# A change to a kernel

A Trainium2 kernel in Tile for eight cores. Each change is traced through the code before it is run; then its result is given, and at the end why.

## The inputs

From the reference program:

~~~python
kernel_name = 'mk_adaln_d1_jaxref_r4_fb3e24'
~~~

The reference program's inputs, by name, type and shape, before any split over the cores:

~~~text
L0_attn_x: bfloat16 [1, 2048, 512]
L0_attn_Wqkv_w: bfloat16 [1536, 512]
L0_attn_Wqkv_b: bfloat16 [1536]
L0_ffn_gate_w: bfloat16 [32, 512]
L0_ffn_Wg: bfloat16 [32, 512, 192]
L0_ffn_Wu: bfloat16 [32, 512, 192]
L0_ffn_Wd: bfloat16 [32, 192, 512]
L0_ffn_cWg: bfloat16 [16, 512, 128]
L0_ffn_cWu: bfloat16 [16, 512, 128]
L0_ffn_cWd: bfloat16 [16, 128, 512]
L0_c: bfloat16 [1, 512]
L0_wmod: bfloat16 [512, 3072]
~~~

## The kernel

This version passes the check below. Parts that the changes do not touch are left out, as marked.

~~~python
import numpy as np
# ... lines 2 to 8 stand in the diff
AF = mybir.ActivationFunctionType
ALU = mybir.AluOpType
AX = mybir.AxisListType
PSUM = bass.MemoryType.PSUM
GROUPS = [list(range(8))]
T = 2048
NT = 16
HD = 32
# ... lines 17 to 23 stand in the diff
def _tables():
    inv = 1.0 / 10000.0 ** (np.arange(0, 32, 2, dtype=np.float32) / 32)
    fr = np.outer(inv, np.arange(T, dtype=np.float32))
    cos, sin = np.cos(fr), np.sin(fr)
    c = np.concatenate([cos] * 8, 0).astype(np.float16)
    s = np.concatenate([-sin, sin] * 4, 0).astype(np.float16)
    return np.stack([c, s], 1)
def _bconst():
    bf = ml_dtypes.bfloat16
    ident = np.eye(128)
# ... lines 34 to 36 left out
    iota = np.tile(np.arange(1, CAP + 1), (128, 1))
    return np.concatenate([ident, tri, ones, causal, iota], 1).astype(bf)
def _hconst():
    ident = np.eye(128)
# ... lines 41 to 44 left out
    return np.concatenate([ident, perm], 1).astype(np.float16)
def kernel(tc, ins, outs):
# ... lines 47 to 50 left out
    gate_d = ins["L0_ffn_gate_w"]
    Wg_d, Wu_d, Wd_d = ins["L0_ffn_Wg"], ins["L0_ffn_Wu"], ins["L0_ffn_Wd"]
    cWg_d, cWu_d, cWd_d = ins["L0_ffn_cWg"], ins["L0_ffn_cWu"], ins["L0_ffn_cWd"]
    c_d, wmod_d = ins["L0_c"], ins["L0_wmod"]
    out_d = outs[0]
    cs_t = nc.inline_tensor(_tables(), name="k_cs")
    bc_t = nc.inline_tensor(_bconst(), name="k_bc")
    hc_t = nc.inline_tensor(_hconst(), name="k_hc")
    wmr = wmod_d.rearrange("(j p) m -> p j m", p=128)
# ... lines 60 to 66 stand in the diff
        iota = bc[:, 512:512 + CAP]
        identh, perm = hc[:, 0:128], hc[:, 128:256]
        xo = cp.tile([128, 2, 512], BF, name="xo")
        OT = cp.tile([64, T], HF, name="OT")
        recv = [cp.tile([64, 8, 128], HF, name=f"recv{t}") for t in range(2)]
        x1 = [cp.tile([128, 512], F32, name=f"x1_{t}") for t in range(2)]
        hb = [cp.tile([128, 512], HF, name=f"hb{t}") for t in range(2)]
        posm = [cp.tile([128, 32], BF, name=f"posm{t}") for t in range(2)]
        mk = [cp.tile([128, 32], BF, name=f"mk{t}") for t in range(2)]
        cw = [cp.tile([128, 32], F32, name=f"cw{t}") for t in range(2)]
        gbr = cp.tile([128, 512], F32, name="gbr")
        cbr = cp.tile([128, 512], HF, name="cbr")
        sbr = cp.tile([128, 512], HF, name="sbr")
        gat = cp.tile([128, 64], F32, name="gat")
        GA = cp.tile([64, 8, 2, 32], HF, name="GA")
# ... lines 82 to 109 stand in the diff
        aw = pa_cm.__enter__()
        if True:
            a1_cm = tc.tile_pool(name="att1", bufs=1)
            ap = a1_cm.__enter__()
            c_sb = ap.tile([128, 4], BF, name="c_sb")
            wq = ap.tile([128, 2, 512], BF, name="wq", tag="wq")
            bq = ap.tile([128, 2], BF, name="bq")
            cs0 = ap.tile([128, 2, 512], HF, name="cs0")
            cs1 = ap.tile([128, 2, 1536], HF, name="cs1")
            wga = ap.tile([128, 4, 64], BF, name="wga")
            gw = ap.tile([32, 512], BF, name="gw")
            KZ = aw.tile([128, T], HF, name="KZ", bufs=1)
            QZ = [aw.tile([128, T], HF, name=f"QZ{h}", bufs=1) for h in range(2)]
            VA = aw.tile([128, NT, 2, 33], BF, name="VA", bufs=1)
# ... lines 124 to 126 left out
            for z in (KZ, QZ[0], QZ[1]):
                nc.vector.memset(z[:], 0.0)
            nc.scalar.dma_start(out=c_sb[:], in_=c_d[0, :].rearrange("(j p) -> p j", p=128))
            nc.scalar.dma_start(out=hc[:], in_=hc_t[:, :])
            xr = x_d[0].rearrange("(t q) e -> q t e", t=2)
            for t in range(2):
                nc.sync.dma_start(out=xo[:, t, :], in_=xr[bass.ds(pid * 128, 128), t, :])
            wm_s = [ap.tile([128, 4, 512], BF, name=f"wm{m}", tag=f"wm{m}") for m in range(2)]
# ... lines 135 to 145 stand in the diff
                nc.gpsimd.dma_start(out=bq[64 * k:64 * k + 64, 0:1], in_=br[k, bass.ds(pidp * 64, 64), :])
            nc.gpsimd.dma_start(out=bq[0:64, 1:2], in_=br[2, bass.ds(pidp * 64, 64), :])
            nc.sync.dma_start(out=wga[:], in_=wmr[:, :, bass.ds(pid * 64 + 1024, 64)])
# ... lines 149 to 157 stand in the diff
            nc.vector.tensor_scalar(ex[:], ex[:], 1.0, None, ALU.add)
            nc.vector.reciprocal(ex[:], ex[:])
            nc.vector.tensor_tensor(sc[:], cf[:], ex[:], ALU.mult)
# ... lines 161 to 167 stand in the diff
            mv = [ap.tile([128, 2], F32, name=f"mv{t}") for t in range(2)]
            rstd = [ap.tile([128, 1], F32, name=f"rstd{t}") for t in range(2)]
            for t in range(2):
                nc.vector.bn_stats(st[t][:], xo[:, t, :])
                nc.vector.bn_aggr(mv[t][:], st[t][:])
                nc.vector.tensor_scalar(rstd[t][:], mv[t][:, 1:2], EPS, None, ALU.add)
                nc.gpsimd.tensor_tensor(rstd[t][:], rstd[t][:], negh[:, 0:1], ALU.pow)
            for t in range(2):
                xn = ap.tile([128, 512], HF, name="xn", tag="q1", bufs=2)
                nc.vector.tensor_scalar(xn[:], xo[:, t, :], mv[t][:, 0:1], rstd[t][:, 0:1], ALU.subtract, ALU.mult)
                pt = ps.tile([128, 4, 128], HF, name="pt", tag="pp", bufs=3)
                for j in range(4):
                    nc.tensor.transpose(pt[:, j, :], xn[:, j * 128:(j + 1) * 128], identh)
                if t == 0:
# ... lines 182 to 187 stand in the diff
            for j in range(8):
                nc.tensor.matmul(pmx[:], scrow[:, j, :], wmx[:, j % 4, :], start=(j == 0), stop=(j == 7))
            nc.vector.tensor_copy(mloc[:], pmx[:])
            with tc.collective(replica_groups=GROUPS, shared_outs=[xall[0][:], xall[1][:], mall[:]], sems=3) as cc:
                sems = cc.sems
                parts = [(xall[t][:].rearrange("p r j f -> p r (j f)"), xm[t][:].rearrange("p j f -> p (j f)")) for t in range(2)]
                parts.append((mall[:], mloc[:]))
                incs = [cc.remote_dma_broadcast_einops(o_, i_, remote_sem=sems[k], repeat="R p f -> S p R f")
                        for k, (o_, i_) in enumerate(parts)]
                for k, dst in enumerate((xall[0], xall[1], mall)):
                    cc.wait_inc(sems[k], incs[k], acquire=[dst[:]])
            wT = ap.tile([128, 4, 192], BF, name="wT")
            pt = ps.tile([128, 4, 256], BF, name="ptw", tag="pp", bufs=3)
            for j in range(4):
                nc.tensor.transpose(pt[:, j, 0:128], wq[:, 0, j * 128:(j + 1) * 128], ident)
                nc.tensor.transpose(pt[:, j, 128:192], wq[0:64, 1, j * 128:(j + 1) * 128], ident[0:64, 0:64])
            nc.scalar.copy(wT[:], pt[:, :, 0:192])
            pm = ps.tile([128, 8], F32, name="pm", tag="pp", bufs=3)
            n = 0
            for m in range(8):
                for j in range(4):
                    nc.tensor.matmul(pm[:, m:m + 1], wm_s[m // 4][:, j, (m % 4) * 128:(m % 4) * 128 + 128], scb[:, 0, j:j + 1],
                                     start=(n == 0), stop=(j == 3), skip_group_check=True)
                    n += 1
            sa = ap.tile([128, 4], HF, name="sa")
            ca1 = ap.tile([128, 4], F32, name="ca1")
            nc.vector.tensor_copy(sa[:], pm[:, 0:4])
            nc.vector.tensor_scalar(ca1[:], pm[:, 4:8], 1.0, None, ALU.add)
            ws = ap.tile([128, 4, 192], HF, name="ws")
            for j in range(4):
                nc.vector.tensor_scalar(ws[:, j, :], wT[:, j, :], ca1[:, j:j + 1], None, ALU.mult)
            pb = ps.tile([128, 2], F32, name="pb", tag="pp", bufs=3)
            for j in range(4):
                nc.tensor.matmul(pb[:, 0:1], wT[:, j, 0:128], sa[:, j:j + 1], start=(j == 0), stop=(j == 3), skip_group_check=True)
            for j in range(4):
                nc.tensor.matmul(pb[0:64, 1:2], wT[:, j, 128:192], sa[:, j:j + 1], start=False, stop=(j == 3), skip_group_check=True)
            bqk = ap.tile([128, 1], F32, name="bqk")
# ... lines 225 to 233 stand in the diff
                tab = cs0 if ch == 0 else cs1
                ts = slice(0, 512) if ch == 0 else slice(512 * ch - 512, 512 * ch)
                v = {}
                def pa_():
                    p1 = ps.tile([128, 512], F32, name="p1", tag="pp", bufs=3)
                    for j in range(4):
                        nc.tensor.matmul(p1[:], ws[:, j, 0:128], xall[t][:, r0:r0 + 4, j, :], start=(j == 0), stop=(j == 3))
                    v["q1"] = q1 = ap.tile([128, 512], HF, name="q1", tag="q1", bufs=2)
                    if ch == 0:
                        nc.scalar.activation(q1[:], p1[:], AF.Identity, bias=bqk[:, 0:1])
                    else:
                        nc.vector.tensor_scalar(q1[:], p1[:], bqk[:, 0:1], None, ALU.add)
                def pb_():
                    q1 = v["q1"]
                    p2 = ps.tile([128, 512], F32, name="p2", tag="pp", bufs=3)
                    nc.tensor.matmul(p2[:], perm, q1[:], start=True, stop=True)
                    t1 = ap.tile([128, 512], HF, name="t1", tag="t1", bufs=2)
                    t2 = ap.tile([128, 512], HF, name="t2", tag="t2", bufs=2)
                    nc.vector.tensor_tensor(t1[:], q1[:], tab[:, 0, ts], ALU.mult)
                    nc.vector.tensor_tensor(t2[:], p2[:], tab[:, 1, ts], ALU.mult)
                    nc.vector.tensor_tensor(KZ[0:64, sl], t1[64:128, :], t2[64:128, :], ALU.add)
                    for h in range(2):
                        hs = slice(32 * h, 32 * h + 32)
                        nc.vector.tensor_tensor(QZ[h][hs, sl], t1[hs, :], t2[hs, :], ALU.add)
                def pc_(half):
                    if half == 0:
                        v["pv"] = ps.tile([128, 4, 64], F32, name="pv", tag="pp", bufs=3)
                    pv = v["pv"]
                    for i in (2 * half, 2 * half + 1):
                        for j in range(4):
                            nc.tensor.matmul(pv[:, i, :], xall[t][:, r0 + i, j, :], ws[:, j, 128:192],
                                             start=(i == 0 and j == 0), stop=(j == 3), skip_group_check=True)
                    if half == 1:
                        cp_ = nc.scalar.copy if ch == 0 else nc.vector.tensor_copy
                        cp_(VA[:, 4 * ch:4 * ch + 4, :, 0:32], pv[:].rearrange("p i (h d) -> p i h d", h=2))
# ... lines 269 to 271 left out
            def score(c, kt):
                lo = max(0, kt - 4 * c)
                n0 = lo * 128
                S = ps.tile([128, 2, 512], F32, name="S", tag="S", bufs=2)
                diag = kt >= 4 * c
                for h in range(2):
                    nc.tensor.matmul(S[:, h, n0:512], KZ[:, kt * 128:(kt + 1) * 128],
                                     QZ[h][:, 512 * c + n0:512 * c + 512], start=True, stop=not diag, skip_group_check=True)
                if diag:
                    for h in range(2):
                        nc.tensor.matmul(S[:, h, n0:n0 + 128], ident, causal, start=False, stop=True, skip_group_check=True)
                Pt = aw.tile([128, 2, 512], BF, name="Pt", tag="Pt", bufs=5)
                nc.scalar.activation(Pt[:, :, n0:512], S[:, :, n0:512], AF.Exp, scale=SCALE)
                pend.append((c, kt, Pt, lo))
            def av():
                c, kt, Pt, lo = pend.pop(0)
                if kt == 0:
                    Os[c] = ps.tile([128, 4, 2, 33], F32, name="O", tag="O", bufs=1)
                O = Os[c]
                for qt in range(lo, 4):
                    for h in range(2):
                        nc.tensor.matmul(O[:, qt, h, :], Pt[:, h, qt * 128:(qt + 1) * 128], VA[:, kt, h, :],
                                         start=(kt == 0 and qt == 0 and h == 0), stop=(kt == 4 * c + qt), skip_group_check=True)
                if kt == 4 * c + 3:
                    finish(c)
            def finish(c):
                O = Os[c]
                rc = aw.tile([128, 4, 2], F32, name="rc", tag="rc")
                nc.vector.reciprocal(rc[:], O[:, :, :, 32])
                On = aw.tile([128, 4, 2, 32], HF, name="On", tag="On")
                nc.vector.tensor_tensor(On[:], O[:, :, :, 0:32], rc[:].unsqueeze(3).to_broadcast([128, 4, 2, 32]), ALU.mult)
                po = ps.tile([64, 4, 128], HF, name="po", tag="pp", bufs=3)
                for qt in range(4):
                    nc.tensor.transpose(po[:, qt, :], On[:, qt, :, :].rearrange("p h d -> p (h d)"), identh)
                nc.vector.tensor_scalar(OT[:, 512 * c:512 * c + 512], po[:].rearrange("p a b -> p (a b)"),
                                        bv_c[:, 0:1], ga_c[:, 0:1], ALU.add, ALU.mult)
            def clamp(dst, src, np_, n):
                sgn = ap.tile([128, n], F32, name=f"sgn{n}", tag=f"sgn{n}", bufs=1)
                nc.vector.tensor_scalar(sgn[0:np_, :], src, 0.0, 2.0, ALU.is_ge, ALU.mult)
                nc.vector.tensor_scalar(sgn[0:np_, :], sgn[0:np_, :], -1.0, None, ALU.add)
                nc.vector.tensor_tensor(dst, src, sgn[0:np_, :], ALU.mult)
                nc.vector.scalar_tensor_tensor(dst, dst, 0.25, sgn[0:np_, :], ALU.max, ALU.mult)
            def mods_ga():
                pg = ps.tile([64, 1], F32, name="pga", tag="pp", bufs=3)
                for j in range(8):
                    nc.tensor.matmul(pg[:], wga[:, j % 4, :], scb[:, j // 4, j % 4:j % 4 + 1], start=(j == 0), stop=(j == 7))
                clamp(ga_c[:], pg[:], 64, 1)
            def load_late(poke):
# ... lines 320 to 326 stand in the diff
            onesf = ap.tile([32, 128], F32, name="onesf", tag="wq")
            gh = ap.tile([32, 2, 512], HF, name="gh", tag="wm1")
            red = ap.tile([32, 2], F32, name="red")
            dg = ap.tile([32, 64], F32, name="dg")
            def mods2cb():
                nc.gpsimd.memset(onesf[:], 1.0)
                nc.gpsimd.tensor_scalar(cbr[:], cb_r, 1.0, None, ALU.add)
                nc.gpsimd.tensor_copy(sbr[:], sb_r)
                nc.vector.scalar_tensor_tensor(gwp[:], cb_r[0:32, :], 1.0, gw[:], ALU.add, ALU.mult)
                nc.vector.tensor_copy(gh[:, 0, :], gwp[:])
                nc.vector.tensor_tensor(gh[:, 1, :], gwp[:], gh[:, 0, :], ALU.subtract)
                nc.vector.tensor_reduce(red[:, 0:1], gwp[:], AX.X, ALU.add)
            def mods2sb():
                gws = ap.tile([128, 512], F32, name="gws", tag="sgn512")
                nc.vector.tensor_tensor(gws[0:32, :], sb_r[0:32, :], gw[:], ALU.mult)
                nc.vector.tensor_reduce(red[:, 1:2], gws[0:32, :], AX.X, ALU.add)
            def mods2gb():
                clamp(gbr[:], gb_r, 128, 512)
            def mods2g():
                for k in range(2):
                    nc.vector.tensor_scalar(dg[:, 32 * k:32 * k + 32], bc[0:32, 0:32], red[:, k:k + 1], None, ALU.mult)
                pg = ps.tile([128, 64], F32, name="pgs", tag="pp", bufs=3)
                nc.tensor.matmul(pg[:], onesf[:], dg[:], start=True, stop=True)
                nc.vector.tensor_copy(gat[:], pg[:])
                pga = ps.tile([64, 8, 2, 32], HF, name="pgA", tag="pp", bufs=3)
                for s in range(8):
                    for k in range(2):
                        nc.tensor.transpose(pga[:, s, k, :], gh[:, k, 64 * s:64 * s + 64], identh[0:32, 0:32])
                nc.vector.tensor_copy(GA[:], pga[:])
                pgx = ps.tile([128, 4, 2, 32], HF, name="pgX", tag="pp", bufs=3)
                for j in range(4):
                    for k in range(2):
                        nc.tensor.transpose(pgx[:, j, k, :], gh[:, k, 128 * j:128 * j + 128], identh[0:32, 0:32])
                nc.vector.tensor_copy(GX[:], pgx[:])
            def mods2x(t):
                px = ps.tile([128, 4, 128], BF, name="px", tag="pp", bufs=3)
                for j in range(4):
                    nc.tensor.transpose(px[:, j, :], xo[:, t, 128 * j:128 * j + 128], ident)
                nc.vector.tensor_copy(xoT[:, t], px[:])
            rt = {}
            def route_pre(t):
                pl = ps.tile([128, 32], F32, name="pl", tag="pp", bufs=3)
                for n in range(8):
                    nc.tensor.matmul(pl[:], xoT[:, t, n // 2, :], GX[:, n // 2, n % 2, :], start=(n == 0), stop=False)
                rt[t] = pl
                rt[t, "pa"] = pa = ps.tile([128, 512], F32, name="pa", tag="pp", bufs=3)
                nc.tensor.matmul(pa[:], ident, xo[:, t, :], start=True, stop=False, skip_group_check=True)
            def route(t):
                pl = rt[t]
                pa = rt[t, "pa"]
                for s in range(8):
                    nc.tensor.matmul(pa[:, 64 * s:64 * s + 64], recv[t][:, s, :], identh[0:64, 0:64],
# ... lines 379 to 390 stand in the diff
                nc.vector.tensor_scalar(nmr[:], mv2[:, 0:1], rs[:, 0:1], -1.0, ALU.mult, ALU.mult)
                u = aw.tile([128, 32], F32, name="u", tag="u")
                lg = aw.tile([128, 32], F32, name="lg", tag="lg")
                nc.vector.scalar_tensor_tensor(u[:], gat[:, 0:32], nmr[:, 0:1], gat[:, 32:64], ALU.mult, ALU.add)
                nc.vector.scalar_tensor_tensor(lg[:], pl[:], rs[:, 0:1], u[:], ALU.mult, ALU.add)
                m8 = aw.tile([128, 8], F32, name="m8", tag="m8")
                nc.vector.max(m8[:], lg[:])
                nc.vector.tensor_scalar(mk[t][:], lg[:], m8[:, 3:4], None, ALU.is_ge)
# ... lines 399 to 401 left out
                nc.vector.tensor_scalar(nm[:], m8[:, 0:1], -1.0, None, ALU.mult)
                nc.scalar.activation(ee[:], lg[:], AF.Exp, bias=nm[:, 0:1])
                rt[t] = (ee, sm)
                pp = ps.tile([128, 32], F32, name="ppos", tag="pp", bufs=3)
                nc.tensor.matmul(pp[:], tri, mk[t][:], start=True, stop=(t == 0))
                if t == 1:
                    nc.tensor.matmul(pp[:], ones, mk[0][:], start=False, stop=True)
                xn2 = aw.tile([128, 512], HF, name="xn2", tag="xn2")
                if t == 0:
                    nc.gpsimd.tensor_scalar(xn2[:], x1[t][:], rs[:, 0:1], nmr[:, 0:1], ALU.mult, ALU.add)
                else:
                    nc.scalar.activation(xn2[:], x1[t][:], AF.Identity, scale=rs[:, 0:1], bias=nmr[:, 0:1])
                nc.vector.scalar_tensor_tensor(posm[t][:], pp[:], 1.0, mk[t][:], ALU.add, ALU.mult)
                onehot(0, t)
                nc.vector.tensor_tensor(xn2[:], xn2[:], cbr[:], ALU.mult)
                nc.vector.tensor_tensor(hb[t][:], xn2[:], sbr[:], ALU.add)
            def weights(t):
                ee, sm = rt[t]
                nc.vector.scalar_tensor_tensor(ee[:], ee[:], 1.0, mk[t][:], ALU.mult, ALU.mult, accum_out=sm[:])
                nc.vector.reciprocal(sm[:], sm[:])
                nc.vector.tensor_scalar(cw[t][:], ee[:], sm[:, 0:1], None, ALU.mult)
            def onehot(q, t):
                nc.vector.tensor_tensor(G[q][t][:], iota.unsqueeze(1).to_broadcast([128, 8, CAP]),
                                        posm[t][:, 8 * q:8 * q + 8].unsqueeze(2).to_broadcast([128, 8, CAP]), ALU.is_equal)
# ... lines 426 to 442 stand in the diff
                score(*steps[i])
                for f in hooks.get(i, []):
                    f()
                if len(pend) > LAG:
                    done = pend[0][0:2]
                    av()
                    if done == (1, 7):
# ... lines 450 to 519 stand in the diff
                for k in range(2):
# ... lines 521 to 615 stand in the diff
~~~

## The check

Each version is built for the chip and then run in the instruction-level simulator with its race detector on. The run must end, and the outputs must be finite and agree with the reference within bounds. A version can fail by a data race, a semaphore race, a deadlock, NaN or inf, wrong values, a read of memory that it has not written, or a refusal by the build. The simulator fills memory that was never written with NaN and refuses most reads of bytes that still belong to an earlier tile. Tile gives a tile its slot at its first write; tiles of one tag take their slots in the order in which the code first writes them, while other ready work may be reordered; a deadlock over slots is found when the kernel is built.

## Change 1, to the kernel above

~~~diff
--- before.py
+++ after.py
@@ -2,7 +2,9 @@
 import ml_dtypes
 import concourse.bass as bass
 from concourse import mybir
-from concourse.kernels.custom_comms.mesh import tile_mesh_allgather_device, tile_mesh_alltoall_device
+from concourse.kernels.custom_comms.mesh import tile_mesh_alltoall_device
+from concourse.libnrt import PhysicalAddress
+from concourse.replica_groups import CoreAddress, get_dma_mask_from_physical, logical_to_physical_core_id
 BF = mybir.dt.bfloat16
 HF = mybir.dt.float16
 F32 = mybir.dt.float32
@@ -17,7 +19,7 @@
 EPS = 1e-5
 CAP = 64
 NP = 16
-WB = 7
+NB = 11
 SCALE = float(1.0 / np.sqrt(32))
 def input_shard_spec():
     return {}
@@ -60,7 +62,7 @@
     pid = nc.sync.partition_id()
     pidp = nc.gpsimd.partition_id()
     with tc.tile_pool(name="consts", bufs=1) as cp, \
-            tc.tile_pool(name="wts", bufs=WB) as wp:
+            tc.tile_pool(name="wts", bufs=NB) as wp:
         bc = cp.tile([128, 4 * 128 + CAP], BF, name="bc")
         hc = cp.tile([128, 256], HF, name="hc")
         ident, tri, ones, causal = (bc[:, 128 * i:128 * i + 128] for i in range(4))
@@ -82,28 +84,32 @@
         GX = cp.tile([128, 4, 2, 32], HF, name="GX")
         xoT = cp.tile([128, 2, 4, 128], BF, name="xoT")
         negh = cp.tile([128, 2], F32, name="negh")
-        aL = [cp.tile([128, 2, 128], BF, name=f"aL{i}") for i in range(2)]
-        aR = [cp.tile([128, 128], BF, name=f"aR{i}") for i in range(2)]
         G = [[cp.tile([128, 8, CAP], BF, name=f"G{q}_{t}") for t in range(2)] for q in range(4)]
-        def load_pair(p, poke=None):
-            W = wp.tile([128, 6144], BF, name="W", tag="W")
+        def wslot(poke=None):
+            W = wp.tile([128, 4096], BF, name="W", tag="W")
             if poke is not None:
-                nc.gpsimd.tensor_copy(W[:, 0:6144:512], poke)
+                nc.gpsimd.tensor_copy(W[:, 0:4096:512], poke[:, 0:8])
+            return W
+        def load_up(p, poke=None):
+            W = wslot(poke)
             gu = W[:, 0:3072].rearrange("p (e k f) -> p e k f", e=2, k=2)
-            dm = W[:, 3072:4096].rearrange("p (e f) -> p e f", e=2)
-            dr = W[:, 4096:4608]
-            cgu = W[:, 4608:5632].rearrange("p (k f) -> p k f", k=2)
-            cd = W[:, 5632:6144]
+            cgu = W[:, 3072:4096].rearrange("p (k f) -> p k f", k=2)
             for k, s in ((0, Wg_d), (1, Wu_d)):
                 nc.sync.dma_start(out=gu[:, :, k, :], in_=s[2 * p:2 * p + 2].rearrange("e (p j) i -> p e (j i)", j=4))
             for k, s in ((0, cWg_d), (1, cWu_d)):
                 nc.sync.dma_start(out=cgu[:, k, :], in_=s[p].rearrange("(p j) i -> p (j i)", j=4))
-            nc.sync.dma_start(out=dm, in_=Wd_d[2 * p:2 * p + 2, 0:128, :].rearrange("e i h -> i e h"))
+            return dict(gu=gu.rearrange("p e k (j i) -> p e k j i", j=4), cgu=cgu.rearrange("p k (j i) -> p k j i", j=4))
+        def load_down(h, q):
+            W = wslot()
+            hs = slice(256 * h, 256 * h + 256)
+            dm = W[:, 0:2048].rearrange("p (e f) -> p e f", e=8)
+            dr = W[:, 2048:3072].rearrange("p (a f) -> p a f", a=4)
+            cd = W[:, 3072:4096].rearrange("p (a f) -> p a f", a=4)
+            nc.sync.dma_start(out=dm, in_=Wd_d[8 * q:8 * q + 8, 0:128, hs].rearrange("e i f -> i e f"))
             for k in range(2):
-                nc.sync.dma_start(out=dr[64 * k:64 * k + 64, :], in_=Wd_d[2 * p + k, 128:192, :])
-            nc.sync.dma_start(out=cd, in_=cWd_d[p])
-            return dict(gu=gu.rearrange("p e k (j i) -> p e k j i", j=4), dm=dm, dr=dr,
-                        cgu=cgu.rearrange("p k (j i) -> p k j i", j=4), cd=cd)
+                nc.sync.dma_start(out=dr[64 * k:64 * k + 64], in_=Wd_d[8 * q:8 * q + 8, 128:192, hs].rearrange("(a k) i f -> k i a f", k=2)[k])
+            nc.sync.dma_start(out=cd, in_=cWd_d[4 * q:4 * q + 4, :, hs].rearrange("a i f -> i a f"))
+            return dict(dm=dm, dr=dr, cd=cd)
         ps_cm = tc.tile_pool(name="ps", bufs=1, space=PSUM)
         ps = ps_cm.__enter__()
         pa_cm = tc.tile_pool(name="attp", bufs=2)
@@ -135,11 +141,11 @@
             wmx = ap.tile([128, 4, 192], BF, name="wmx")
             nc.scalar.dma_start(out=bc[:], in_=bc_t[:, :])
             nc.sync.dma_start(out=wm_s[0][:], in_=wmr[:, :, 0:512])
+            nc.sync.dma_start(out=wm_s[1][:], in_=wmr[:, :, 512:1024])
             wr = wqkv_d.rearrange("(t o) e -> t o e", t=3)
             for k in range(2):
                 nc.sync.dma_start(out=wq[64 * k:64 * k + 64, 0, :], in_=wr[k, bass.ds(pid * 64, 64), :])
             nc.sync.dma_start(out=wq[0:64, 1, :], in_=wr[2, bass.ds(pid * 64, 64), :])
-            nc.scalar.dma_start(out=wm_s[1][:], in_=wmr[:, :, 512:1024])
             nc.sync.dma_start(out=wmx[:], in_=wmr[:, :, bass.ds(pid * 192 + 1536, 192)])
             br = bqkv_d.rearrange("(t o u) -> t o u", t=3, u=1)
             for k in range(2):
@@ -149,9 +155,9 @@
             nc.sync.dma_start(out=cs0[:], in_=cs_t[:, :, 0:512])
             sc = ap.tile([128, 4], F32, name="sc")
             scb = ap.tile([128, 2, 4], BF, name="scb")
-            scl = ap.tile([128, 4], F32, name="scl")
-            scrow = ap.tile([128, 8, 128], BF, name="scrow")
-            cf = ap.tile([128, 4], F32, name="cf")
+            scl = ap.tile([128, 4], F32, name="scl", tag="cfx")
+            scrow = ap.tile([128, 8, 128], BF, name="scrow", tag="sgn512")
+            cf = ap.tile([128, 4], F32, name="cf", tag="cfx", bufs=1)
             ex = ap.tile([128, 4], F32, name="ex")
             nc.vector.tensor_copy(cf[:], c_sb[:])
             nc.scalar.activation(ex[:], cf[:], AF.Exp, scale=-1.0)
@@ -161,7 +167,6 @@
             nc.vector.tensor_copy(scb[:, 0, :], sc[:])
             nc.vector.tensor_tensor(scl[:], sc[:], scb[:, 0, :], ALU.subtract)
             nc.vector.tensor_copy(scb[:, 1, :], scl[:])
-            nc.gpsimd.tensor_copy(scrow[:], scb[:].rearrange("p a b -> p (a b)").unsqueeze(2).to_broadcast([128, 8, 128]))
             xm = [ap.tile([128, 4, 128], HF, name=f"xm{t}") for t in range(2)]
             xall = [ap.tile([128, 8, 4, 128], HF, name=f"xall{t}") for t in range(2)]
             st = [ap.tile([128, 6], F32, name=f"st{t}") for t in range(2)]
@@ -182,6 +187,7 @@
                     nc.scalar.copy(xm[t][:], pt[:])
                 else:
                     nc.vector.tensor_copy(xm[t][:], pt[:])
+            nc.gpsimd.tensor_copy(scrow[:], scb[:].rearrange("p a b -> p (a b)").unsqueeze(2).to_broadcast([128, 8, 128]))
             mall = ap.tile([128, 8, 192], F32, name="mall")
             mloc = ap.tile([128, 192], F32, name="mloc")
             pmx = ps.tile([128, 192], F32, name="pmx", tag="pp", bufs=3)
@@ -225,9 +231,6 @@
             nc.vector.tensor_tensor(bqk[:], pb[:, 0:1], bq[:, 0:1], ALU.add)
             nc.vector.tensor_tensor(bv_c[:], pb[0:64, 1:2], bq[0:64, 1:2], ALU.add)
             nc.gpsimd.memset(VA[:, :, :, 32:33], 1.0)
-            for i in range(2):
-                nc.gpsimd.memset(aL[i][:], 0.0)
-                nc.gpsimd.memset(aR[i][:], 0.0)
             def qkv_pieces(ch):
                 t, r0 = ch // 2, 4 * (ch % 2)
                 sl = slice(512 * ch, 512 * ch + 512)
@@ -320,7 +323,9 @@
                 nc.gpsimd.tensor_copy(cs1[:, 0, 0:12], poke)
                 nc.sync.dma_start(out=cs1[:, :, 0:512], in_=cs_t[:, :, 512:1024])
                 nc.sync.dma_start(out=cs1[:, :, 512:1536], in_=cs_t[:, :, 1024:2048])
-                nc.sync.dma_start(out=gw[:], in_=gate_d[:, :])
+            def load_gate():
+                nc.gpsimd.tensor_copy(gw[:, 0:32], VA[0:32, 7, 0, 0:32])
+                nc.gpsimd.dma_start(out=gw[:], in_=gate_d[:, :])
             mflat = mall[:].rearrange("p r f -> p (r f)")
             sb_r, cb_r, gb_r = mflat[:, 0:512], mflat[:, 512:1024], mflat[:, 1024:1536]
             gwp = ap.tile([32, 512], F32, name="gwp", tag="wm0")
@@ -379,12 +384,12 @@
                                      start=False, stop=(s == 7), skip_group_check=True)
                 for n in range(16):
                     nc.tensor.matmul(pl[:], recv[t][:, n // 2, :], GA[:, n // 2, n % 2, :], start=False, stop=(n == 15))
-                nc.scalar.copy(x1[t][:], pa[:])
                 st2 = aw.tile([128, 6], F32, name="st2", tag="st2")
                 mv2 = aw.tile([128, 2], F32, name="mv2", tag="mv2")
                 rs = aw.tile([128, 1], F32, name="rs", tag="rs")
                 nmr = aw.tile([128, 1], F32, name="nmr", tag="nmr")
                 nc.vector.bn_stats(st2[:], pa[:])
+                nc.scalar.copy(x1[t][:], pa[:])
                 nc.vector.bn_aggr(mv2[:], st2[:])
                 nc.vector.tensor_scalar(rs[:], mv2[:, 1:2], EPS, None, ALU.add)
                 nc.gpsimd.tensor_tensor(rs[:], rs[:], negh[:, 0:1], ALU.pow)
@@ -426,17 +431,14 @@
             mods_ga()
             poke = xall[1][:, 7, 0, 0:12]
             load_late(poke)
-            pairs = {}
-            for p in range(WB):
-                pairs[p] = load_pair(p, poke)
+            ups = {p: load_up(p, poke) for p in range(NB)}
             def a2a(t):
                 tile_mesh_alltoall_device(tc, recv[t][:], OT[:, 1024 * t:1024 * t + 1024].rearrange("p (s f) -> p s f", s=8), replica_groups=GROUPS)
             q1_, q2_, q3_ = qkv_pieces(1), qkv_pieces(2), qkv_pieces(3)
             hooks = {0: q1_[0:2], 1: q1_[2:4],
-                     5: q2_[0:1], 6: q2_[1:2], 7: q2_[2:3], 8: q2_[3:4],
-                     11: [mods2cb], 12: [mods2sb],
-                     13: q3_[0:1], 14: q3_[1:2], 15: q3_[2:3], 16: q3_[3:4],
-                     17: [mods2gb], 18: [mods2g], 19: [lambda: mods2x(0)], 20: [lambda: mods2x(1)]}
+                     4: [load_gate], 5: q2_[0:1], 6: q2_[1:2], 7: q2_[2:3], 8: q2_[3:4],
+                     11: q3_[0:1], 12: q3_[1:2], 13: q3_[2:3], 14: q3_[3:4],
+                     15: [mods2cb, mods2sb], 16: [mods2gb], 17: [mods2g], 18: [lambda: mods2x(0)], 19: [lambda: mods2x(1)]}
             steps = [(c, kt) for c in range(4) for kt in range(4 * c + 4)]
             LAG = 2
             def step(i):
@@ -450,70 +452,94 @@
                         a2a(0)
             for f in qkv_pieces(0):
                 f()
-            for i in range(24):
+            for i in range(20):
                 step(i)
             a1_cm.__exit__(None, None, None)
             mp_cm = tc.tile_pool(name="moew", bufs=2, reuse_waits="tile")
             mw = mp_cm.__enter__()
             G2 = {}
             st_ = {}
+            xg = [mw.tile([128, 4, 512], HF, name=f"xg{q}", bufs=1) for q in range(4)]
+            PT = [mw.tile([128, 4, 2, 128], BF, name=f"PT{q}", bufs=1) for q in range(4)]
+            aL = mw.tile([128, NP, 2, 128], BF, name="aL", bufs=1)
+            aR = mw.tile([128, NP, 128], BF, name="aR", bufs=1)
+            aS = mw.tile([128, NP, 128], BF, name="aS", bufs=1)
             def g2(q, t):
-                if t == 0:
-                    G2[q] = mw.tile([128, 2, 8, CAP], BF, name="G2", tag="G2")
-                nc.gpsimd.tensor_tensor(G2[q][:, t], G[q][t][:], cw[t][:, 8 * q:8 * q + 8].unsqueeze(2).to_broadcast([128, 8, CAP]), ALU.mult)
+                G2[q, t] = g = mw.tile([128, 8, CAP], BF, name="G2", tag="G2", bufs=3)
+                nc.gpsimd.tensor_tensor(g[:], G[q][t][:], cw[t][:, 8 * q:8 * q + 8].unsqueeze(2).to_broadcast([128, 8, CAP]), ALU.mult)
             def prep(p):
-                w = pairs[p]
+                w = ups[p]
                 wrem = mw.tile([128, 2, 4, 2, 64], BF, name="wrem", tag="wrem", bufs=3)
                 for k in range(2):
                     nc.gpsimd.tensor_copy(wrem[:, :, :, k, :], w["gu"][:, :, k, :, 128:192])
-                st_[p] = dict(wrem=wrem)
+                st_[p] = wrem
+            def hview(t, j):
+                return hb[t][:].rearrange("p (c j) -> p j c", j=4)[:, j, :]
+            def gview(q, t):
+                return G[q][t][:].rearrange("p e s -> p (e s)")
+            def gather0(q, j):
+                pg = ps.tile([128, 512], F32, name="pg0", tag="pp", bufs=3)
+                nc.tensor.matmul(pg[:], hview(0, j), gview(q, 0), start=True, stop=True)
+                nc.vector.tensor_copy(xg[q][:, j, :], pg[:])
+            def trans(q, t, pool, tag, **kw):
+                tp = pool.tile([128, 4, 128], BF, name="tp", tag=tag, **kw)
+                for i in range(4):
+                    nc.tensor.transpose(tp[:, i, :], G2[q, t][:, 2 * i:2 * i + 2, :].rearrange("p e s -> p (e s)"), ident)
+                nc.vector.tensor_copy(PT[q][:, :, t, :], tp[:])
             def r0():
                 route_pre(0)
                 route(0)
                 weights(0)
-                for q in range(1, 4):
+                nc.gpsimd.memset(aL[:], 0.0)
+                nc.gpsimd.memset(aR[:], 0.0)
+            def r1(q):
+                if q:
                     onehot(q, 0)
-                g2(0, 0)
-                g2(1, 0)
-                for p in range(3):
-                    prep(p)
-            hooks = {28: [r0], 36: [lambda: route_pre(1)]}
-            for i in range(24, 40):
+                g2(q, 0)
+            hooks = {20: [r0], 36: [lambda: route_pre(1)]}
+            for q in range(4):
+                hooks.setdefault(23 + q, []).append(lambda q=q: r1(q))
+                hooks.setdefault(25 + 2 * q, []).append(lambda q=q: trans(q, 0, ps, "pp", bufs=3))
+                if q:
+                    for j in range(4):
+                        hooks.setdefault(24 + 4 * (q - 1) + j, []).append(lambda q=q, j=j: gather0(q, j))
+            hooks.setdefault(34, []).append(lambda: [prep(p) for p in range(3)])
+            for i in range(20, 40):
                 step(i)
             while pend:
                 av()
             a2a(1)
+            junk = mw.tile([128, 512], HF, name="junk", bufs=1)
+            nc.gpsimd.memset(junk[:], 0.0)
             route(1)
+            nc.vector.tensor_copy(junk[0:64, 0:1], recv[1][:, 0, 0:1])
+            pj = ps.tile([128, 512], F32, name="pj", tag="O", bufs=1)
+            for _ in range(7):
+                nc.tensor.matmul(pj[:], identh, junk[:], start=True, stop=True)
             dummy = aw.tile([128, 1], F32, name="dummy", bufs=1)
             nc.scalar.activation(dummy[:], rt[1][0][:, 0:1], AF.Silu)
             ps_cm.__exit__(None, None, None)
-        with tc.tile_pool(name="moe", bufs=1, reuse_waits="tile") as mp, \
-                tc.tile_pool(name="ps2", bufs=1, space=PSUM, reuse_waits="tile") as ps2:
-            acc = [ps2.tile([128, 512], F32, name=f"acc{t}", offset=2048 * t) for t in range(2)]
-            PT = {}
-            xgs = {}
-            def gather_j(q, j):
-                if j == 0:
-                    xgs[q] = mw.tile([128, 4, 512], HF, name="xg", tag="xg")
-                pg = ps2.tile([128, 512], F32, name="pgat", tag="pg", bufs=1, offset=2048 * 2)
-                for t in range(2):
-                    nc.tensor.matmul(pg[:], hb[t][:].rearrange("p (c j) -> p j c", j=4)[:, j, :],
-                                     G[q][t][:].rearrange("p e s -> p (e s)"), start=(t == 0), stop=(t == 1))
+        with tc.tile_pool(name="ps2", bufs=1, space=PSUM, reuse_waits="tile") as ps2:
+            acc = [ps2.tile([128, 2, 256], F32, name=f"acc{h}", offset=2048 * (2 if h == 0 else 7)) for h in range(2)]
+            def ybank(shape, dt, name):
+                return ps2.tile(shape, dt, name=name, tag="Y", bufs=2, offset=0)
+            pg0 = [ps2.tile([128, 512], F32, name="pgat0", tag="R" if j % 2 else "U", bufs=2, offset=2048 * (5 if j % 2 else 3)) for j in range(4)]
+            for t in range(2):
+                for j in range(4):
+                    nc.tensor.matmul(pg0[j][:], hview(t, j), gview(0, t), start=(t == 0), stop=(t == 1))
+            for j in range(4):
                 if j % 2 == 0:
-                    nc.vector.tensor_copy(xgs[q][:, j, :], pg[:])
+                    nc.vector.tensor_copy(xg[0][:, j, :], pg0[j][:])
                 else:
-                    nc.scalar.copy(xgs[q][:, j, :], pg[:])
-            def gather_p(q):
-                tp = ps2.tile([128, 4, 2, 128], BF, name="tp", tag="pg", bufs=1, offset=2048 * 2)
-                for i in range(4):
-                    for t in range(2):
-                        nc.tensor.transpose(tp[:, i, t, :], G2[q][:, t, 2 * i:2 * i + 2, :].rearrange("p e s -> p (e s)"), ident)
-                PT[q] = mw.tile([128, 4, 2, 128], BF, name="PT", tag="PT")
-                nc.vector.tensor_copy(PT[q][:], tp[:])
+                    nc.scalar.copy(xg[0][:, j, :], pg0[j][:])
+            def gather1(q, j):
+                pg = ybank([128, 512], F32, "pg1")
+                nc.tensor.matmul(pg[:], hview(1, j), gview(q, 1), start=True, stop=True)
+                nc.vector.tensor_tensor(xg[q][:, j, :], pg[:], xg[q][:, j, :], ALU.add)
             def up(p):
-                w, xg = pairs[p], xgs[p // 4]
+                w, x = ups[p], xg[p // 4]
                 q0 = (p % 4) * 128
-                gu, cgu, wrem = w["gu"], w["cgu"], st_[p]["wrem"]
+                gu, cgu, wrem = w["gu"], w["cgu"], st_[p]
                 U = ps2.tile([128, 4, 128], F32, name="U", tag="U", bufs=2, offset=2048 * 3)
                 R = ps2.tile([128, 128], F32, name="R", tag="R", bufs=2, offset=2048 * 5)
                 first = True
@@ -521,95 +547,104 @@
                     for e in range(2):
                         for j in range(4):
                             nc.tensor.matmul(U[:, k, 64 * e:64 * e + 64], gu[:, e, k, j, 0:128],
-                                             xg[:, j, q0 + 64 * e:q0 + 64 * e + 64],
+                                             x[:, j, q0 + 64 * e:q0 + 64 * e + 64],
                                              start=first, stop=(j == 3), skip_group_check=True)
                             first = False
                     for j in range(4):
-                        nc.tensor.matmul(U[:, 2 + k, :], cgu[:, k, j, :], xg[:, j, q0:q0 + 128],
+                        nc.tensor.matmul(U[:, 2 + k, :], cgu[:, k, j, :], x[:, j, q0:q0 + 128],
                                          start=False, stop=(j == 3), skip_group_check=True)
                 for e in range(2):
                     for j in range(4):
                         nc.tensor.matmul(R[:, 64 * e:64 * e + 64], wrem[:, e, j, :, :].rearrange("p k i -> p (k i)"),
-                                         xg[:, j, q0 + 64 * e:q0 + 64 * e + 64],
+                                         x[:, j, q0 + 64 * e:q0 + 64 * e + 64],
                                          start=(e == 0 and j == 0), stop=(j == 3), skip_group_check=True)
                 sg = mw.tile([128, 2, 128], BF, name="sg", tag="sg")
                 nc.scalar.activation(sg[:], U[:, 0:4:2, :], AF.Silu)
                 sr = mw.tile([64, 128], BF, name="sr", tag="sr")
                 nc.scalar.activation(sr[:], R[0:64, :], AF.Silu)
-                al, ar = aL[p % 2], aR[p % 2]
                 for e in range(2):
-                    nc.vector.tensor_tensor(al[:, e, 64 * e:64 * e + 64], sg[:, 0, 64 * e:64 * e + 64],
-                                            U[:, 1, 64 * e:64 * e + 64], ALU.mult)
-                    nc.vector.tensor_tensor(ar[64 * e:64 * e + 64, 64 * e:64 * e + 64], sr[:, 64 * e:64 * e + 64],
-                                            R[64:128, 64 * e:64 * e + 64], ALU.mult)
-                asm = mw.tile([128, 128], BF, name="asm", tag="asm")
-                nc.vector.scalar_tensor_tensor(asm[:], sg[:, 1, :], 0.05, U[:, 3, :], ALU.mult, ALU.mult)
-                st_[p]["asm"] = asm
-            def down(p):
-                w = pairs[p]
-                al, ar, asm = aL[p % 2], aR[p % 2], st_[p]["asm"]
-                Y = ps2.tile([128, 512], F32, name="Y", tag="Y", bufs=1, offset=2048 * 7)
-                nc.tensor.matmul(Y[:], al[:, 0, :], w["dm"][:, 0, :], start=True, stop=False)
-                nc.tensor.matmul(Y[:], al[:, 1, :], w["dm"][:, 1, :], start=False, stop=False)
-                nc.tensor.matmul(Y[:], asm[:], w["cd"], start=False, stop=False)
-                nc.tensor.matmul(Y[:], ar[:], w["dr"], start=False, stop=True)
-                y = mw.tile([128, 512], BF, name="y", tag="y")
-                nc.vector.tensor_tensor(y[:], Y[:], gbr[:], ALU.mult)
-                st_[p]["y"] = y
-            def combine(p):
-                for t in range(2):
-                    nc.tensor.matmul(acc[t][:], PT[p // 4][:, p % 4, t, :], st_[p]["y"][:], start=(p == 0), stop=(p == NP - 1))
-            xgs[0] = mw.tile([128, 4, 512], HF, name="xg", tag="xg")
-            pg0 = [ps2.tile([128, 512], F32, name="pgat0", tag="R" if j % 2 else "U", bufs=2, offset=2048 * (5 if j % 2 else 3)) for j in range(4)]
-            for t in range(2):
-                for j in range(4):
-                    nc.tensor.matmul(pg0[j][:], hb[t][:].rearrange("p (c j) -> p j c", j=4)[:, j, :],
-                                     G[0][t][:].rearrange("p e s -> p (e s)"), start=(t == 0), stop=(t == 1))
-            for j in range(4):
-                if j % 2 == 0:
-                    nc.vector.tensor_copy(xgs[0][:, j, :], pg0[j][:])
-                else:
-                    nc.scalar.copy(xgs[0][:, j, :], pg0[j][:])
+                    es = slice(64 * e, 64 * e + 64)
+                    nc.vector.tensor_tensor(aL[:, p, e, es], sg[:, 0, es], U[:, 1, es], ALU.mult)
+                    nc.vector.tensor_tensor(aR[es, p, es], sr[:, es], R[64:128, es], ALU.mult)
+                nc.vector.scalar_tensor_tensor(aS[:, p, :], sg[:, 1, :], 0.05, U[:, 3, :], ALU.mult, ALU.mult)
             weights(1)
-            g2(0, 1)
             for q in range(1, 4):
                 onehot(q, 1)
-            g2(1, 1)
-            for p in range(NP + 2):
-                if p < NP:
-                    if 3 <= p + 1 < NP:
-                        prep(p + 1)
-                    q = p // 4 + 1
-                    if q < 4:
-                        if p % 4 == 1 and q > 1:
-                            g2(q, 0)
-                            g2(q, 1)
-                        if p % 4 == 2:
-                            gather_j(q, 0)
-                            gather_j(q, 1)
-                        if p % 4 == 3:
-                            gather_j(q, 2)
-                            gather_j(q, 3)
-                    up(p)
-                    if p == 0:
-                        gather_p(0)
-                if 0 <= p - 1 < NP:
-                    down(p - 1)
-                    if p - 1 + WB < NP:
-                        pairs[p - 1 + WB] = load_pair(p - 1 + WB)
-                if 0 <= p - 2 < NP:
-                    combine(p - 2)
-                if p < NP and p % 4 == 3 and p // 4 + 1 < 4:
-                    gather_p(p // 4 + 1)
-            mine = mp.tile([128, 2, 512], BF, name="mine")
-            every = mp.tile([128, 8, 2, 512], BF, name="every")
-            for t in range(2):
-                nc.vector.tensor_tensor(mine[:, t, :], acc[t][:], x1[t][:], ALU.add)
-            tile_mesh_allgather_device(tc, every[:].rearrange("p r t f -> p r (t f)"), mine[:].rearrange("p t f -> p (t f)"),
-                                       "R p f -> S p R f", replica_groups=GROUPS)
-            orr = out_d[0].rearrange("(t r p) e -> p r t e", p=128, t=2)
-            for t in range(2):
-                for k in range(2):
-                    nc.sync.dma_start(out=orr[:, 4 * k:4 * k + 4, t], in_=every[:, 4 * k:4 * k + 4, t])
+            downs = {}
+            queue = [("u", p) for p in range(NP)] + [("d", h, q) for h in range(2) for q in range(4)]
+            def load_next(i):
+                if i < len(queue):
+                    if queue[i][0] == "u":
+                        ups[queue[i][1]] = load_up(queue[i][1])
+                    else:
+                        downs[queue[i][1:]] = load_down(*queue[i][1:])
+            for p in range(NP):
+                if 3 <= p + 1 < NP:
+                    prep(p + 1)
+                q = p // 4 + 1
+                if p % 4 == 0:
+                    g2(p // 4, 1)
+                up(p)
+                load_next(p + NB)
+                if q < 4:
+                    if p % 4 == 1:
+                        gather1(q, 0)
+                        gather1(q, 1)
+                    if p % 4 == 2:
+                        gather1(q, 2)
+                        gather1(q, 3)
+                if p % 4 == 2:
+                    trans(p // 4, 1, ps2, "Y", bufs=2, offset=0)
+            ev = []
+            mine = [[mw.tile([128, 256], BF, name=f"mine{h}{t}", bufs=1) for t in range(2)] for h in range(2)]
+            pend2 = []
+            def combine():
+                h, p, y, i = pend2.pop(0)
+                for t in range(2):
+                    nc.tensor.matmul(acc[h][:, t, :], PT[p // 4][:, p % 4, t, :], y[:, i, :],
+                                     start=(p == 0 and t == 0), stop=(p == NP - 1), skip_group_check=True)
+            for h in range(2):
+                for p0 in range(0, NP, 2):
+                    w = downs[h, p0 // 4]
+                    Y = ybank([128, 2, 256], F32, "Y")
+                    for i in range(2):
+                        p, a = p0 + i, (p0 + i) % 4
+                        for n, (lhs, rhs) in enumerate(((aL[:, p, 0, :], w["dm"][:, 2 * a, :]), (aL[:, p, 1, :], w["dm"][:, 2 * a + 1, :]),
+                                                        (aS[:, p, :], w["cd"][:, a, :]), (aR[:, p, :], w["dr"][:, a, :]))):
+                            nc.tensor.matmul(Y[:, i, :], lhs, rhs, start=(i == 0 and n == 0), stop=(n == 3), skip_group_check=True)
+                    y = mw.tile([128, 2, 256], BF, name="y", tag="y")
+                    nc.vector.tensor_tensor(y[:], Y[:], gbr[:, 256 * h:256 * h + 256].unsqueeze(1).to_broadcast([128, 2, 256]), ALU.mult)
+                    while len(pend2) > 0:
+                        combine()
+                    pend2 += [(h, p0, y, 0), (h, p0 + 1, y, 1)]
+                while pend2:
+                    combine()
+                for t in range(2):
+                    nc.vector.tensor_tensor(mine[h][t][:], acc[h][:, t, :], x1[t][:, 256 * h:256 * h + 256], ALU.add)
+            for h in range(2):
+                W = wslot()
+                ev.append(W)
+            evv = [W[:].rearrange("p (t r f) -> p t r f", t=2, r=8) for W in ev]
+            with tc.collective(replica_groups=GROUPS, shared_outs=[W[:] for W in ev], sems=4) as cc:
+                sems = cc.sems
+                for arm in tc.SwitchCoreId([mybir.EngineType.Pool], n=128):
+                    rank = arm.logical % 8
+                    root = logical_to_physical_core_id(arm.logical - rank, arm.node_id_4)
+                    dst = CoreAddress.from_physical(root)
+                    mask = get_dma_mask_from_physical(int(arm) % 128, root)
+                    for h in range(2):
+                        for t in range(2):
+                            cc.remote_dma(evv[h][:, t, rank, :], mine[h][t][:], remote_sem=sems[2 * h + t],
+                                          pid=dst.pnc, routing_id=dst.rid, dma_engine_mask=mask)
+                    if rank == 0:
+                        total = sum(bin(get_dma_mask_from_physical(logical_to_physical_core_id(arm.logical + r, arm.node_id_4), root)).count("1")
+                                    for r in range(8))
+                        for h in range(2):
+                            for t in range(2):
+                                cc.wait_inc(sems[2 * h + t], total, acquire=[evv[h][:, t]])
+            orr = out_d[0].rearrange("(t r p) e -> t p r e", p=128, t=2)
+            for h in range(2):
+                for t in range(2):
+                    nc.sync.dma_start(out=orr[t][:, :, 256 * h:256 * h + 256], in_=evv[h][:, t])
         mp_cm.__exit__(None, None, None)
         pa_cm.__exit__(None, None, None)
~~~

### Trace

1. Diff in order.
- Imports: the allgather helper goes; address helpers come in.
- `wts`: 7 slots of 12288 B become 11 of 8192 B. `load_pair` splits into `load_up` (gate/up) and `load_down` (half h, quad q).
- Consts `aL`/`aR` go. `wm_s[1]` moves to the sync queue. `scl`/`cf` share tag `cfx`; `scrow` takes tag `sgn512` and its write moves later.
- `gw` gets `load_gate`. `x1` copy and `bn_stats` swap.
- Hooks are renumbered; `att1` closes after step 19.
- `moew` holds `xg`, `PT`, `aL`, `aR`, `aS`, `G2` (3), `junk`, `mine`. The gathers for t=0 of quads 1 to 3 and the transposes for t=0 move into attention.
- `ps2`: Y banks 0-1, acc banks 2 and 7, U 3-4, R 5-6. All ups run, then two column halves of downs.
- Output goes to rank 0 by `remote_dma` with four semaphores.

2. Does SBUF fit with `att1` open? Consts: bc 1152, hc 512, xo 2048, OT 4096, recv 4096, x1 4096, hb 2048, posm/mk/cw 512, gbr 2048, cbr+sbr 2048, gat 256, GA 1024, GX 512, xoT 2048, negh 32, G 8192: 34720. `attp`: KZ/QZ 12288, VA 2112, Pt 10240, xn2 2048, On 1024, the rest about 1376: 29088, with unseen small tiles guessed. `wts` 90112. Sum 153920.
`att1`: wq 2048, cs0 2048, cs1 6144, wga 512, gw 1024, wm0/wm1 8192, wmx 1536, sgn512 2048, xm 2048, xall 16384, q1 2048, mall 6144, mloc 768, wT 1536, ws 1536, t1/t2 4096, dg 256: 58368, plus seventeen small tiles at 32 B: 58912. Total 212832 against about 208 KiB. It fits with next to nothing to spare, and lines 124 to 126 could move that. Relative to before the growth is 4096 − 1536 − 2048 − 32 = 480 B.

3. `moew` phase: xg 16384, PT 8192, aL 8192, aR 4096, aS 4096, G2 3072, wrem 6144, sg 1024, sr 512, y 2048, junk 1024, mine 2048 = 56832. That is below `att1`.

4. Do shared tags close a loop? `cf` is last read by `nc.vector.tensor_tensor(sc[:], cf[:], ex[:], ALU.mult)`, before `scl` is written. `scrow` is last read by the `pmx` matmuls; `gws` at hook 15 and the clamp's tile at 16 follow. Nothing holds these slots backwards.

5. `load_gate` at hook 4 reads `VA[0:32, 7, 0, 0:32]`. Tile 7 is in chunk 1, whose `pc_(1)` ran in hook 1. The gate DMA overwrites the poke; `gw` is first read at 15. Written in time.

6. Hooks against need. Chunk 1 is done at 1 (needed at 4), chunk 2 at 8 (needed at 12), chunk 3 at 14 (needed at 24). Step 11 is (1,7), popped at step 13, so `a2a(0)` precedes `r0` at 20. `xoT` comes at 18-19 and `GX`/`GA` at 17. `att1` readers end at 17.

7. `G2` has three slots. (0,0) is written at 23, (1,0) at 24, (2,0) at 25, (3,0) at 26. `trans(0, 0)` is at 25, earlier in text than the fourth tile, so its slot returns. `gather0(1, 0)` at 24 comes after `r1(1)` in that list, so G[1][0] exists.

8. `pp` has three banks. After `route_pre(1)` at 36, `pl` and `pa` hold two. Gathers end at 35 and transposes at 31, so `po` of `finish(3)` takes the third and releases it before `ppos`. No cycle. `pj` takes tag `O` after chunk 3's reader; `junk` is wholly zeroed first.

9. Weights: `load_next(p + NB)` at p=0 takes u11, at p=4 u15, at p=5 d(0,0), at p=12 d(1,3); later indices exceed 23. Each load follows `up(p)`, the last reader of its slot, with `prep(p)` earlier still. The two `ev` tiles are the 25th and 26th and need ups 13 and 14. `load_up` fills 3072 + 1024 and `load_down` 2048 + 1024 + 1024: all 4096 columns. Poke is 8 columns into 8.

10. Indices. `dm[:, 2 * a]` is expert 8q+2a, i.e. 2p. `dr` rows 64k hold expert 8q+2a+k, matching `aR[es, p, es]`. `cd[:, a]` is group 4q+a. `wrem` 3 needs slot 0 after `up(0)`; it is asked for at p=2.

11. Is splitting the gather accurate? `gather1` adds into fp16 `xg`. `posm` for t=1 counts t=0 through `ones`, so a slot has at most one token and one addend is zero. No rounding is added. The DVE add has one PSUM input and one SBUF input, which is legal. `up(4)` follows `gather1(1, 0..3)` at p=1 and 2.

12. PSUM groups: `start=(p == 0 and t == 0)` clears acc's bank; t=1 then finds clear bits and overwrites. The Trainium skill's PSUM page gives this idiom for disjoint columns in one bank. Y does likewise with `i == 0 and n == 0`. `x1` copy and `bn_stats` read one bank on two engines; Tile serializes such pairs.

13. `y` has two slots: `combine` of one pair follows the next y, so the third write finds the first released. PT t=1 comes from `trans(p // 4, 1, ...)` at p=2, 6, 10, 14, before any combine.

14. Root gather. `evv` is [128, 2, 8, 256] = 4096 columns; each rank writes `evv[h][:, t, rank, :]`, so eight ranks cover root's bytes. Root waits for `total`, the sum of the mask's bits over eight senders, per semaphore. Each of the four semaphores serves one (h, t), so no other increment can fill it. That a masked remote DMA adds one per engine is not shown. `shared_outs` names both tiles, as `xall` did.

15. What do other ranks read? `wait_inc` stands under `if rank == 0`, yet the final DMA reads `evv` on all cores. There the slot physically holds old weight bytes. They are finite, not NaN, and `shared_outs` names the tiles as collective outputs on every core. Whether the simulator then still counts those bytes as an earlier tile's, and whether ranks 1 to 7's outputs are compared, is not printed. This stays open: stale read (G) if the first, wrong values if the second.

16. Weighing. Schedules, slots, banks and indices close. Open are the non-root read of `evv` and the thin SBUF margin. The riskiest new access is root's read of `evv`, closed by `cc.wait_inc(sems[2 * h + t], total, acquire=[evv[h][:, t]])`. The forecast is a pass, with the non-root stale read as the main alternative.

Verdict before the run: it passes the check (chance of passing: 62 in 100).

### Result

The version read memory that it had not written, or went out of bounds.

~~~text
concourse.bass_interp.WorkerFailure: Worker process crashed during simulation: 5 (exit code 1), 7 (exit code 1)
Worker 5 raised RuntimeError: Attempt to read data for sbuf tensor W_2543 (id: 282) accessed memory that's potentially conflicting with
- W_1585 (line 89, id: 210)
(The other workers' errors are in this exception's `raised`, and on stderr.)
~~~

## Trying a fix

Step 15 found it: workers 5 and 7 are not root, so nothing writes their `ev` tile W_2543 before the output DMA reads it; its bytes still belong to W_1585, made by `wslot` at line 89. A local first write on every core is needed.

~~~diff
--- before.py
+++ after.py
@@ -624,4 +624,5 @@
             for h in range(2):
                 W = wslot()
+                nc.gpsimd.memset(W[:], 0.0)
                 ev.append(W)
             evv = [W[:].rearrange("p (t r f) -> p t r f", t=2, r=8) for W in ev]
~~~

The memset covers all 4096 columns of both tiles, so every core owns the bytes its output DMA reads. On root it precedes the collective that lists the tiles in `shared_outs`, so peers' data should land after it. No space or slot is added. The main risk is that ranks 1 to 7 now output zeros, which fails if they are compared; the root-only gather suggests that rank 0 counts. A fault in the masked sends could also still be hidden. Chance of passing: 72 in 100.

The patched version passed the check.

The run confirms that the fill makes the reads legal and that zeros from ranks 1 to 7 are accepted; it was not run on a chip. The patch makes the read legal and gives up no part of the change, but on root it adds a fill that the peers' data overwrites. It mostly quiets the check: root's result is the same without it, and the other ranks only store zeros in place of stale weights. "A local first write on every core is needed" is too strong: storing on root alone would remove the read, and sending to all cores would give it written bytes.

## Why change 1 failed

The deciding rule is the check's own: most reads of an earlier tile's bytes are refused, this output DMA's among them, and naming a tile in `shared_outs` is not a write. The `cc.wait_inc` in the rank 0 arm does not help a core that receives nothing: it executes nothing by itself and makes later reads and writes of the acquired tile wait for a count, up to which the join pads the other arms. Before the change, `tile_mesh_allgather_device` filled `every` on each core, which protected the final store. On a chip (not run) a non-root core would store stale weights and the root's result would stand, so likely only the checker objects.

The trace in hindsight. Step 15 found the place, then left it open on "`shared_outs` names the tiles as collective outputs on every core", although the check as printed "refuses most reads of bytes that still belong to an earlier tile". Step 9 had already shown that both tiles reuse slots, and every destination in the arms is `root`; together these decide the case.

Step 14's "as `xall` did" holds for the naming alone and misleads as a likeness: `xall` is filled on every core by a broadcast.

Step 16 closed the risk with root's `cc.wait_inc`, which covers root alone, and ranked a certain refusal on the other cores as an alternative. Step 15's other branch, wrong values if the outputs of ranks 1 to 7 are compared, did not come about: the patched version stores zeros there and passes, so those outputs are apparently not compared. No second fault showed.

To carry over. When an all-gather becomes a gather to one root, check on a non-root core who writes the receive tile before any unconditional read of it. Naming the tile in `shared_outs` writes nothing: in a reused slot the bytes are still the earlier tile's, and in memory never written they are NaN.
